# A change to a kernel

A Trainium2 kernel in raw Bass. Each change is traced through the code before it is run; then its result is given, and at the end why.

## The inputs

From the reference program:

~~~python
kernel_name = 'mk_sandwich_d2_jaxref_r8_1e046e'
~~~

The reference program's inputs, by name, type and shape:

~~~text
L0_attn_x: float32 [2, 512, 256]
L0_attn_wq: float32 [256, 256]
L0_attn_wk: float32 [64, 256]
L0_attn_wv: float32 [64, 256]
L0_attn_wo: float32 [256, 256]
L0_ffn_W1: float32 [1024, 256]
L0_ffn_W2: float32 [256, 1024]
L0_ffn_W3: float32 [1024, 256]
L1_attn_Wk: float32 [256, 256]
L1_attn_bk: float32 [256]
L1_attn_Wv: float32 [256, 256]
L1_attn_bv: float32 [256]
L1_attn_Wr: float32 [256, 256]
L1_attn_br: float32 [256]
L1_attn_Wo: float32 [256, 256]
L1_attn_bo: float32 [256]
L1_attn_tmk: float32 [256]
L1_attn_tmv: float32 [256]
L1_attn_tmr: float32 [256]
L1_attn_u: float32 [256]
L1_attn_w: float32 [256]
L1_ffn_gate_w: float32 [256, 32]
L1_ffn_wg: float32 [32, 256, 96]
L1_ffn_wu: float32 [32, 256, 96]
L1_ffn_wd: float32 [32, 96, 256]
L1_ffn_sg: float32 [256, 704]
L1_ffn_su: float32 [256, 704]
L1_ffn_sd: float32 [704, 256]
L1_ffn_seg: float32 [256, 1]
~~~

## The kernel

This version passes the check below. Parts that the changes do not touch are left out, as marked.

~~~python
from contextlib import ExitStack, contextmanager
import numpy as np
import concourse.bass as bass
from concourse import mybir
F32 = mybir.dt.float32
F32R = mybir.dt.float32r
BF16 = mybir.dt.bfloat16
U32 = mybir.dt.uint32
I32 = mybir.dt.int32
ALU = mybir.AluOpType
ACT = mybir.ActivationFunctionType
AX = mybir.AxisListType
P = 128
D = 256
DC = D // P
B, T = 2, 512
N = B * T
TILES = N // P
TPB = T // P
# ... lines 20 to 38 left out
TMR, TMK, TMV, UK, WD, BK, BV, BR = range(8)
# ... lines 40 to 43 left out
class Chain:
    def __init__(self, eng, sem):
        self.eng, self.sem, self.n, self.off = eng, sem, 0, 0
    def step(self, ins):
        ins.then_inc(self.sem, 1)
        self.n += 1
        return ins
    def settle(self):
        self.eng.wait_ge(self.sem, self.off + self.n)
    @contextmanager
    def loop(self, count, per):
        before = self.n
        with self.eng.Fori(0, count) as i:
# ... lines 57 to 60 left out
def need(eng, sem, value):
    if not isinstance(value, int) or value > 0:
        eng.wait_ge(sem, value)
def sandwich_kernel(nc, x, consts, wq, wk, wv, wo, w1, w3, w2, mix_w, vecs, bo, route_w, moe_w,
                    select, out):
    ctx = ExitStack()
    with ctx:
        def sem(name):
            return ctx.enter_context(nc.semaphore(name))
        at = [(nc.sbuf_base + 31) // 32 * 32]
        SIZE = {F32: 4, F32R: 4, BF16: 2, U32: 4, I32: 4}
        def sb(name, shape, dt):
            size = int(np.prod(shape[1:])) * SIZE[dt]
            t = nc.alloc_sbuf_tensor_at(name, shape, dt, offset=at[0])
            at[0] += (size + 31) // 32 * 32
            assert at[0] <= nc.sbuf_usable_end, (name, at[0])
            return t
        xa = sb("xa", [P, TILES, D], F32)
        xb = sb("xb", [P, TILES, D], F32)
# ... lines 80 to 83 left out
        ones = sb("ones", [P, P], F32)
# ... lines 85 to 89 left out
        before = sb("before", [P, P], BF16)
        onesb = sb("onesb", [P, P], BF16)
        pad = sb("pad", [P, XW], F32)
        halfneg = sb("halfneg", [P, TILES], F32)
        st6 = sb("st6", [P, TILES, 6], F32)
        mv = sb("mv", [P, TILES, 2], F32)
        ve = sb("ve", [P, TILES], F32)
        rstd = sb("rstd", [P, TILES], F32)
# ... lines 98 to 101 left out
        nmr = sb("nmr", [P, TILES], F32)
        nmrz = sb("nmrz", [P, TILES], F32)
# ... lines 104 to 109 left out
        w2lo = sb("w2lo", [P, HC, D], F32R)
        att_at = at[0]
        att = sb("att", [P, NG * TPB * 32], F32)
        vec = sb("vec", [P, 8, DC], F32)
# ... lines 114 to 119 stand in the diff
            at[0] = start
            made = [sb(*w) for w in wanted]
            return made, at[0]
        region = at[0]
# ... lines 124 to 148 left out
        (cols_hi, cols_lo, rows, h_hi, h_lo), end = place(
            half_q, ("cols_hi", [P, DC, N], F32R), ("cols_lo", [P, DC, N], F32R),
            ("rows", [P, TILES, XW], F32), ("h_hi", [P, 2, T], F32R), ("h_lo", [P, 2, T], F32R))
# ... lines 152 to 164 left out
        (gate_hi, gate_lo, bo_sb), end = place(
            end, ("gate_hi", [P, DC, RW], F32R), ("gate_lo", [P, DC, RW], F32R),
            ("bo_sb", [P, D], F32))
        (logits, top8, topi, topf, wtop, wsum, eq, mask), end = place(
            end, ("logits", [P, TILES, RW], F32), ("top8", [P, TILES, 8], F32),
            ("topi", [P, TILES, 8], U32), ("topf", [P, TILES, 8], F32),
            ("wtop", [P, TILES, TOPK + 1], F32), ("wsum", [P, TILES, 2], F32),
            ("eq", [P, TPB, TOPK, E], F32), ("mask", [P, TILES, E], BF16))
        (nb0, nb1, in0, in1, ex0, jump, lim0, own, onesE, pos, late, destf, dest), end = place(
# ... lines 174 to 177 left out
            ("destf", [P, TPB, TOPK], F32), ("dest", [P, TILES, TOPK], U32))
        (idn, placi, placf, thri, thr, blki, blk, blkA, blkB, etab, ids), end = place(
            end, ("idn", [P, TILES, TOPK], I32), ("placi", [P, 2 * BLOCKS], I32),
# ... lines 181 to 205 left out
        (ycomb,), _ = place(wgu_at, ("ycomb", [P, TILES, TOPK, D], F32))
        (diag,), _ = place(half_q, ("diag", [P, len(SUMMED), TOPK, P], F32))
        (decay, gain), _ = place(att_at, ("decay", [P, DC, T], F32), ("gain", [P, DC, T], F32))
        (num, den), _ = place(wsg_at, ("num", [P, DC, T], F32), ("den", [P, DC, T], F32))
        def chunk(c, part):
            return schunk0[:, 0, part, :] if c == 0 else schunks[:, c - 1, part, :]
        ps = ctx.enter_context(nc.psum_tensor("ps", [P, 8, 512], F32))
# ... lines 213 to 225 left out
        s_dve = sem("vector_order")
# ... lines 227 to 271 left out
        s_tail = sem("routing_weights_and_vectors_loaded")
# ... lines 273 to 280 left out
        rows_ready = sem("rows_ready")
        nmr_ready = sem("row_shifts_ready")
# ... lines 283 to 299 left out
        proj_k = sem("key_projection_done")
        proj_v = sem("value_projection_done")
        proj_r = sem("receptance_projection_done")
        k_read = sem("key_projection_read")
        gain_done = sem("gain_ready")
        v_read = sem("value_projection_read")
# ... lines 306 to 312 stand in the diff
        route_ex = sem("routing_exponent_ready")
        route_exp = sem("routing_exp_done")
        s_ids = sem("token_ids_ready")
# ... lines 316 to 343 left out
        yc_in = [sem(f"slots_loaded_{i}") for i in range(TILES)]
# ... lines 345 to 348 left out
        zs_done = sem("shared_rows_scaled")
# ... lines 350 to 361 left out
        ORDER = (("cols", 0), ("rows", 2), ("values", 0), ("cols", 1), ("rows", 3),
                 ("values", 1), ("cols", 2), ("rows", 4), ("values", 2), ("cols", 3),
                 ("rows", 5), ("values", 3), ("next", 0), ("cols", 4), ("next", 1))
        def slots(body):
            for n in range(SLOTS):
                body(n, n % 2, n // 2)
        def lane(rg, rows):
# ... lines 369 to 374 stand in the diff
            return k if b == 0 and turn < 2 else 4 + 2 * b + k
        TURNS = {(0, 0): 0, (1, 0): 1, (0, 1): 2, (1, 1): 3, (3, 0): 4, (3, 1): 5}
        ALL_TURNS = {(0, 0): 0, (1, 0): 1, (0, 1): 2, (1, 1): 3, (2, 0): 4, (2, 1): 5,
# ... lines 378 to 381 left out
        def z_bank(part, b):
            return 2 if part == 0 and b == 0 else 4 if part == 3 else 4 + 2 * b
        def z_tile(part, b, t):
            return ps[:, z_bank(part, b) + t // 2, (t % 2) * D:(t % 2 + 1) * D]
# ... lines 386 to 394 left out
        def _(sp):
# ... lines 396 to 406 left out
            sp.dma_start(vec[:, :, :], vecs).then_inc(s_vec, 16)
# ... lines 408 to 419 left out
            def load_k(b, first, last):
                sp.wait_ge(k_spilled, 32 * (b + 1))
                for rg in range(2):
                    for j in range(2):
                        sp.dma_start(
                            k_all[64 * rg + 16 * j:64 * rg + 16 * j + 16,
                                  (b * NKV + first) * T:(b * NKV + last) * T].bitcast(F32)
                            .rearrange("r (k t) -> r k t", t=T),
                            k_dram[j, :, b * T:(b + 1) * T]
                            .rearrange("(r k) t -> r k t", k=NKV)[:, first:last, :])\
                            .then_inc(k_rest if first else k_in[b], 16)
# ... lines 431 to 456 left out
            def slot(n, par, pair):
# ... lines 458 to 490 left out
            sp.dma_start(gate_raw[:, :, :], route_w.rearrange("(k p) o -> p k o", p=P))\
                .then_inc(s_tail, 16)
            sp.dma_start(iota[:, :], consts[:, 3 * P:3 * P + E]).then_inc(s_tail, 16)
            sp.dma_start(bo_sb[:, :], bo.to_broadcast((P, D))).then_inc(s_tail, 16)
            sp.wait_ge(s_pad, 3)
            for n in range(6):
                sp.dma_start(
                    x_sorted[n * 8 * P:(n + 1) * 8 * P, :].rearrange("(b p) f -> p b f", p=P),
                    pad[:, :].unsqueeze(1).to_broadcast((P, 8, XW))).then_inc(s_sorted, 16)
# ... lines 500 to 516 left out
            sp.wait_ge(wkv_lo, DC * B)
# ... lines 518 to 523 left out
            sp.wait_ge(x_scattered, 16 * TOPK * TILES)
            for i in range(BLOCKS):
# ... lines 526 to 528 left out
                for n, first in enumerate(first_rows(i)):
                    sp.dma_start(xblk[half(n), i % XR, :], x_sorted[first:first + HB, :])\
# ... lines 531 to 545 left out
        def _(pool):
# ... lines 547 to 549 left out
            none = zero[:, :, :].to_broadcast((P, 2, 2 * TPB))
# ... lines 551 to 555 left out
            pool.memset(ones[:], 1.0).then_inc(s_ready, 1)
# ... lines 557 to 564 left out
            def power(n):
# ... lines 566 to 568 left out
                pool.tensor_tensor(rstd[:, h], ve[:, h], halfneg[:, h], ALU.pow)\
# ... lines 570 to 584 left out
            for width in (1, 2, 4):
# ... lines 586 to 588 left out
                ins = pool.tensor_tensor(b4[:, :, 1], a4[:, :, 0], a4[:, :, 1], ALU.subtract)
# ... lines 590 to 596 left out
            pool.tensor_tensor(w2lo[:, :, :], w2b[:, :, :], w2hi[:, :, :].bitcast(F32),
                               ALU.subtract).then_inc(butterfly, 1)
# ... lines 599 to 602 left out
            def hide(par, first, last, column, width):
                tiles = probs[:, par, first:last, :].rearrange("p u (b c) -> p (u b) c", c=width)
# ... lines 605 to 608 left out
            def slot(n, par, pair):
# ... lines 610 to 615 left out
                if has(n, 0):
# ... lines 617 to 622 left out
                    pool.tensor_tensor(m3[:, par, :, 1, :], pairs,
                                       m3[:, par, :, 0, :].bitcast(F32),
                                       ALU.subtract).then_inc(msplit, 1)
# ... lines 626 to 632 left out
                if after in (0, 1):
                    pool.wait_ge(w2_hi_done, 2)
                    c = slice(after * HC // 2, (after + 1) * HC // 2)
                    pool.tensor_tensor(w2lo[:, c, :], w2a[:, c, :], w2hi[:, c, :].bitcast(F32),
                                       ALU.subtract).then_inc(w2_lo_done, 1)
                if after in (3, 4):
                    raw, hi, lo = ((w1raw, w1hi, w1lo), (w3raw, w3hi, w3lo))[after - 3]
                    pool.wait_ge(w13_hi, after - 2)
                    for k in range(DC):
                        pool.tensor_tensor(lo[:, k, :], raw[:, k, :], hi[:, k, :].bitcast(F32),
                                           ALU.subtract).then_inc(w13_lo, 1)
# ... lines 644 to 653 left out
            pool.tensor_tensor(rwlo[:, :, :, :], rwraw[:, :, :, :], rwhi[:, :, :, :].bitcast(F32),
                               ALU.subtract).then_inc(rw_lo, 1)
            pool.wait_ge(s_tail, 48)
            chain.step(pool.tensor_copy(gate_hi[:, :, :], gate_raw[:, :, :]))
            chain.settle()
            pool.tensor_tensor(gate_lo[:, :, :], gate_raw[:, :, :], gate_hi[:, :, :].bitcast(F32),
                               ALU.subtract).then_inc(gate_split, 1)
            pool.iota(idn[:, :, :], [[P * TOPK, TILES], [1, TOPK]], base=0,
# ... lines 662 to 671 left out
            def mix_low(b, q):
                for k in range(DC):
                    pool.wait_ge(mix_hi, (3 * b + q) * DC + k + 1)
                    pool.tensor_tensor(m_lo[:, q, k, :], mixed[:, (3 * b + q) % 2, k, :],
                                       m_hi[:, q, k, :].bitcast(F32), ALU.subtract)\
                        .then_inc(mix_lo, 1)
            def chunk_low(c):
                pool.wait_ge(m_hi_ready, c + 1)
                pool.tensor_tensor(chunk(c, 1), sraw[:, c % 2, :], chunk(c, 0).bitcast(F32),
                                   ALU.subtract).then_inc(m_lo_ready, 1)
            def scatter(u):
                pool.wait_ge(dest_ready, u // TPB + 1)
                pool.wait_ge(dest_cols, u // TPB + 1)
                for j in range(TOPK):
                    pool.indirect_dma_start(
                        out=x_sorted, out_offset=bass.IndirectOffsetOnAxis(
                            ap=dest[:, u, j:j + 1], axis=0),
                        in_=rows[:, u, :], in_offset=None).then_inc(x_scattered, 16)
            power(6)
            power(7)
            for q in range(3):
                mix_low(0, q)
# ... lines 694 to 703 stand in the diff
            for c in range(3, SHARED):
                chunk_low(c)
            pool.wait_ge(s_sorted, 6 * 16)
            scatter(0)
# ... lines 708 to 710 left out
            for u in range(2, TILES):
# ... lines 712 to 722 left out
        def _(dve):
            chain = Chain(dve, s_dve)
            def rows_of_batch(b):
                h = slice(b * TPB, (b + 1) * TPB)
                dve.wait_ge(ln_rstd, b + 1)
                chain.step(dve.scalar_tensor_tensor(nmr[:, h], mv[:, h, 0], -1.0, rstd[:, h],
# ... lines 729 to 732 left out
                for t in range(TPB):
                    u = b * TPB + t
                    dve.tensor_scalar(xn0[:, t, :], xa[:, u, :], rstd[:, u:u + 1], nmr[:, u:u + 1],
                                      ALU.mult, ALU.add).then_inc(ln_rows, 1)
            def cols_low(b):
                cs = slice(b * T, (b + 1) * T)
                for k in range(DC):
                    dve.wait_ge(hi_done, 2 * b + k + 1)
                    dve.tensor_tensor(cols0_lo[:, k, cs], ps[:, 2 * b + k, :],
                                      cols0_hi[:, k, cs].bitcast(F32), ALU.subtract)\
# ... lines 743 to 770 left out
            for b in range(B):
# ... lines 772 to 774 left out
                dve.tensor_tensor(kparts[b][:, 1, :], ps[0:64, 2 * b, :],
                                  kparts[b][:, 0, :].bitcast(F32), ALU.subtract)\
                    .then_inc(k_split, 1)
                for m in range(DC):
                    dve.wait_ge(q_scaled, DC * b + m + 1)
                    dve.scalar_tensor_tensor(
                        qparts[b][:, 1, m, :], ps[:, 4 + 2 * b + m, :], qsc[:, 0:1],
                        qparts[b][:, 0, m, :].bitcast(F32), ALU.mult, ALU.subtract)\
                        .then_inc(q_split, 1)
            dve.wait_ge(s_vec, 16)
            chain.step(dve.tensor_tensor(so2[:, :], wsc[:, 3:4], wsc[:, 3:4], ALU.mult))
            for q, v in enumerate(MIXES):
# ... lines 787 to 794 stand in the diff
            def statistics(b, source):
                for t in range(TPB):
                    chain.step(dve.bn_stats(st6[:, b * TPB + t, :], source(t)))
                chain.settle()
                for t in range(TPB):
                    chain.step(dve.bn_aggr(mv[:, b * TPB + t, :], st6[:, b * TPB + t, :]))
                chain.settle()
            def out_stats(part, b):
                h = slice(b * TPB, (b + 1) * TPB)
                if part % 2 == 0:
# ... lines 805 to 821 stand in the diff
                else:
                    dve.tensor_scalar(ve[:, h], mv[:, h, 1], LN_EPS, None, ALU.add)\
                        .then_inc(ln_var, 1)
            def out_apply(part, b):
                old, new = ((xa, xb), (xb, xa))[part % 2]
                h = slice(b * TPB, (b + 1) * TPB)
                dve.wait_ge(ln_rstd, POWERS.index((part, b, 0)) + 3)
                if part == 0:
                    chain.step(dve.tensor_scalar(rstd[:, h], rstd[:, h], wsc[:, 3:4], None,
                                                 ALU.mult))
                    chain.settle()
                else:
                    dve.wait_ge(x_new, NORMS.index((part - 1, b)) + 1)
# ... lines 835 to 843 stand in the diff
                new = (xb, xa)[part % 2]
                h = slice(b * TPB, (b + 1) * TPB)
                dve.wait_ge(z_read, (NORMS.index((part, b)) + 1) * TPB)
                statistics(b, lambda t: new[:, b * TPB + t, :])
                dve.tensor_scalar(ve[:, h], mv[:, h, 1], LN_EPS, None, ALU.add)\
                    .then_inc(ln_var, 1)
            def in_shift(part, b):
                h = slice(b * TPB, (b + 1) * TPB)
# ... lines 852 to 857 stand in the diff
                dve.wait_ge(ln_rstd, POWERS.index((part, b, 1)) + 3)
                chain.step(dve.scalar_tensor_tensor(nmr[:, h], mv[:, h, 0], -1.0, rstd[:, h],
                                                    ALU.mult, ALU.mult))
                chain.settle()
                for t in range(b * TPB, (b + 1) * TPB):
                    dve.tensor_scalar(rows[:, t, 0:D], new[:, t, :], rstd[:, t:t + 1],
                                      nmr[:, t:t + 1], ALU.mult, ALU.add).then_inc(rows_ready, 1)
            def split_low(turn, b):
                for k in range(DC):
                    dve.wait_ge(cols_h, DC * TURNS[turn, b] + k + 1)
                    dve.tensor_tensor(cols_lo[:, k, b * T:(b + 1) * T],
                                      ps[:, col_bank(turn, b, k), :],
                                      cols_hi[:, k, b * T:(b + 1) * T].bitcast(F32),
                                      ALU.subtract).then_inc(cols_l, 1)
            def slot(n, par, pair):
                for u, (qt, hp, nh) in enumerate(ROWS):
# ... lines 874 to 898 left out
                    if u == DIV_AT and has(n, 4) and n % 2:
# ... lines 900 to 905 left out
                        for two in range(2):
                            at = (g - 1 + two) % 4 * 32
                            dve.tensor_tensor(
# ... lines 909 to 911 left out
                                rsum[:, :, :, two].unsqueeze(3).to_broadcast((P, TPB, GQ, HD)),
# ... lines 913 to 917 left out
                if n == NG + 1:
                    out_stats(0, 0)
                    out_apply(0, 0)
                if n == NG + 2:
                    in_apply(0, 0)
# ... lines 923 to 934 left out
            def hidden_low(u):
# ... lines 936 to 939 left out
                dve.tensor_tensor(h_lo[:, par, :], hf[:, par, :], h_hi[:, par, :].bitcast(F32),
                                  ALU.subtract).then_inc(h_lo_done, 1)
# ... lines 942 to 944 left out
            def mixes(b, q):
                for k in range(DC):
                    n = (3 * b + q) * DC + k
                    dve.wait_ge(mix_tmp, n + 1)
                    if n >= 2 * DC:
                        dve.wait_ge(mix_lo, n - 2 * DC + 1)
                    dve.scalar_tensor_tensor(
# ... lines 952 to 964 stand in the diff
                    dve.wait_ge(proj_v, 2 * b + m + 1)
# ... lines 966 to 971 stand in the diff
                    chain.step(dve.tensor_tensor_scan(num[:, m, :], decay[:, m, :],
                                                      num[:, m, :], 0.0, ALU.mult, ALU.add))
                    chain.settle()
                elif step <= 2:
                    part = slice((step - 1) * T // 2, step * T // 2)
                    chain.step(dve.reciprocal(gain[:, m, part], den[:, m, part]))
                elif step == 3:
                    chain.settle()
                    chain.step(dve.tensor_tensor(num[:, m, :], num[:, m, :], gain[:, m, :],
                                                 ALU.mult))
                    chain.settle()
                    dve.wait_ge(proj_r, 2 * b + m + 1)
                    dve.scalar_tensor_tensor(den[:, m, :], ps[:, 4 + 2 * b + m, :],
# ... lines 985 to 994 stand in the diff
                dve.memset(xT[:, :, 0:1], 0.0).then_inc(xt_zero, 1)
            dve.wait_ge(pv_done, NG)
            def block_constants():
                dve.wait_ge(s_const2, 7)
                chain.step(dve.memset(rows[:, :, D + TOPK:XW], 0.0))
# ... lines 1000 to 1009 left out
                chain.step(dve.tensor_copy(rows[:, :, D + TOPK + 1:D + 2 * TOPK + 1], idn[:, :, :]))
# ... lines 1011 to 1017 left out
            for u in range(B * HC - 2):
# ... lines 1019 to 1021 left out
                if u == 1:
                    out_stats(0, 1)
                if u == 2:
                    out_apply(0, 1)
                if u == 3:
                    in_apply(0, 1)
                if u == 5:
                    split_low(1, 1)
                if u == HC - 1:
                    out_stats(1, 0)
                if u == HC:
                    out_apply(1, 0)
# ... lines 1034 to 1041 stand in the diff
            hidden_low(B * HC - 2)
            mlp_gate(B * HC - 1)
            scan(0, 1, 0)
            hidden_low(B * HC - 1)
            scan(0, 0, 1)
            out_stats(1, 1)
            scan(0, 0, 2)
            out_apply(1, 1)
# ... lines 1050 to 1056 stand in the diff
                chain.step(dve.tensor_copy(
                    logits[:, h, :],
                    ps[:, 5 + 2 * b, 0:TPB * RW].rearrange("p (t c) -> p t c", c=RW)))
                chain.settle()
# ... lines 1061 to 1065 left out
                chain.step(dve.tensor_tensor(
                    wtop[:, h, 0:TOPK], top8[:, h, 0:TOPK],
                    top8[:, h, 0:1].to_broadcast((P, TPB, TOPK)), ALU.subtract))
# ... lines 1069 to 1074 left out
                chain.step(dve.tensor_tensor(
                    eq[:, :, :, :], iota[:, :].unsqueeze(1).unsqueeze(1).to_broadcast(shape),
                    topf[:, h, 0:TOPK].unsqueeze(3).to_broadcast(shape), ALU.is_equal))
# ... lines 1078 to 1081 left out
            def route_weights(b):
# ... lines 1083 to 1089 left out
                dve.tensor_tensor(
                    wtop[:, h, 0:TOPK], wtop[:, h, 0:TOPK],
                    wsum[:, h, 0:1].to_broadcast((P, TPB, TOPK)), ALU.mult).then_inc(w_ready, 1)
            def to_own(rank):
                chain.step(dve.scalar_tensor_tensor(
                    pos[:, :, :], rank, float(HB),
                    own[:, :].unsqueeze(1).to_broadcast((P, TPB, E)), ALU.is_lt, ALU.mult))
            def route_places(b):
# ... lines 1098 to 1102 left out
                chain.step(dve.tensor_tensor(
                    over[:, :, :], total.unsqueeze(2).to_broadcast((P, E, LIMITS)),
                    thr[:, :].unsqueeze(1).to_broadcast((P, E, LIMITS)), ALU.is_gt))
                if b == 1:
                    chain.step(dve.tensor_tensor(
                        late[:, :, :], rank, lim0[:, :].unsqueeze(1).to_broadcast(grid),
# ... lines 1109 to 1114 left out
                if b == 0:
# ... lines 1116 to 1120 left out
                    chain.step(dve.scalar_tensor_tensor(
                        ex0[:, :], in0[:, :], float(E - 1), nb0[:, :], ALU.add, ALU.subtract))
                    chain.settle()
                    chain.step(dve.tensor_tensor(own[:, :], iota[:, :], ex0[:, :], ALU.subtract))
# ... lines 1125 to 1127 left out
                    chain.step(dve.tensor_tensor(
                        late[:, :, :], pos[:, :, :], ex0[:, :].unsqueeze(1).to_broadcast(grid),
                        ALU.add))
                else:
                    chain.step(dve.tensor_tensor(nb1[:, :], nb1[:, :], nb0[:, :], ALU.subtract))
# ... lines 1133 to 1136 left out
                    chain.step(dve.tensor_tensor(jump[:, :], in1[:, :], nb1[:, :], ALU.subtract))
                    chain.settle()
                    chain.step(dve.tensor_tensor(jump[:, :], jump[:, :], in0[:, :],
                                                 ALU.subtract))
                    chain.settle()
                    chain.step(dve.tensor_tensor(
                        late[:, :, :], late[:, :, :],
                        jump[:, :].unsqueeze(1).to_broadcast(grid), ALU.mult))
                    chain.settle()
                    chain.step(dve.tensor_tensor(
                        late[:, :, :], late[:, :, :],
                        ex0[:, :].unsqueeze(1).to_broadcast(grid), ALU.add))
# ... lines 1149 to 1156 left out
                chain.step(dve.tensor_tensor(
                    eq[:, :, :, :], eq[:, :, :, :],
                    pos[:, :, :].unsqueeze(2).to_broadcast(shape), ALU.mult))
# ... lines 1160 to 1162 left out
                dve.tensor_copy(rows[:, h, D:D + TOPK], destf[:, :, :]).then_inc(dest_cols, 1)
# ... lines 1164 to 1182 left out
            def shared_gate(s):
                mlp_gate(B * HC + s)
            def shared_low(s):
                hidden_low(B * HC + s)
            def shared_unit(s):
                mlp_unit(B * HC + s)
            mixes(1, 0)
# ... lines 1190 to 1205 stand in the diff
            split_low(3, 0)
            scan(1, 0, 4)
            scan(1, 1, 3)
            route_top(0)
            scan(1, 1, 4)
            shared_gate(0)
# ... lines 1212 to 1228 stand in the diff
            route_weights(1)
            for s in range(7, 2 * SHARED):
                shared_unit(s)
            def block_in(i):
# ... lines 1233 to 1285 left out
            def last_rstd():
# ... lines 1287 to 1295 left out
                chain.step(dve.scalar_tensor_tensor(rstd[:, h], fault[:, :], 1.5, rough[:, :],
                                                    ALU.add, ALU.mult))
                chain.settle()
            def last_apply(b):
                h = slice(b * TPB, (b + 1) * TPB)
                dve.wait_ge(x_new, NORMS.index((2, b)) + 1)
                chain.step(dve.scalar_tensor_tensor(nmrz[:, h], mv[:, h, 0], -1.0, rstd[:, h],
                                                    ALU.mult, ALU.mult))
                for t in range(b * TPB, (b + 1) * TPB):
                    dve.scalar_tensor_tensor(xa[:, t, :], summed(t), rstd[:, t:t + 1],
                                             xb[:, t, :], ALU.mult, ALU.add).then_inc(z_read, 1)
            dve.wait_ge(zs_done, TILES)
# ... lines 1308 to 1325 left out
        def _(act):
            def ones_rows(b, rg):
                act.copy(k_all[64 * rg + KP:64 * rg + 64, b * NKV * T:(b + 1) * NKV * T]
                         .rearrange("r (n c) -> r n c", c=P),
                         ones[64 * rg + KP:64 * rg + 64, :].unsqueeze(1)
                         .to_broadcast((64 - KP, NKV * T // P, P))).then_inc(k_ones, 1)
# ... lines 1332 to 1365 left out
            def split_high(turn, b):
                for k in range(DC):
                    act.wait_ge(cols_full, DC * ALL_TURNS[turn, b] + k + 1)
                    act.copy(cols_hi[:, k, b * T:(b + 1) * T], ps[:, col_bank(turn, b, k), :])\
                        .then_inc(cols_h, 1)
            def shift(part, b):
                new = (xb, xa)[part % 2]
                act.wait_ge(rows_ready, (NORMS.index((part, b)) + 1) * TPB)
                for t in range(b * TPB, (b + 1) * TPB):
                    ins = act.activation(new[:, t, :], new[:, t, :], ACT.Identity,
                                         bias=nmrz[:, t:t + 1])
                ins.then_inc(x_new, 1)
            def slot(n, par, pair):
                for u in range(2 * CU):
                    if has(n, 2):
# ... lines 1381 to 1384 left out
                        act.activation(probs[:, par, u, :], ps[:, col_unit(g, u), :], ACT.Exp)\
# ... lines 1386 to 1424 left out
            def mixes(b, q):
                act.wait_ge(xt_ready, 2 * b + 2)
                at = (3 * b + q) % 2
                first = (3 * b + q) * DC
                for k in range(DC):
                    need(act, mix_done, first + k - 1)
                    act.mul(mix[:, k, :], xT[:, k, 0:T], omt[:, q, k:k + 1]).then_inc(mix_tmp, 1)
                if b >= 1:
                    act.wait_ge([proj_k, proj_v, proj_r][q], DC * b)
                for k in range(DC):
                    act.wait_ge(mix_done, first + k + 1)
# ... lines 1436 to 1440 left out
            def copy_logits(b):
                act.wait_ge(logit_cols, b + 1)
                if b >= 1:
                    act.wait_ge(route_mm, b)
# ... lines 1445 to 1454 stand in the diff
            def chunk_high(c):
                act.wait_ge(m_loaded[c % 2], c // 2 * 16 + 16)
                if c == 0:
# ... lines 1458 to 1461 left out
            def shared_rows(b):
                act.wait_ge(down_done, B * HC + SHARED * (b + 1))
                act.wait_ge(w_ready, b + 1)
                for t in range(TPB):
                    act.mul(xa[:, b * TPB + t, :], z_tile(3, b, t),
                            wsum[:, b * TPB + t, 1:2]).then_inc(zs_done, 1)
# ... lines 1468 to 1489 left out
            chunk_high(0)
            chunk_high(1)
            def route(b):
# ... lines 1493 to 1501 stand in the diff
            wkv_high(0, 0)
            columns(1)
            mixes(1, 0)
            mixes(1, 1)
            wkv_high(0, 1)
# ... lines 1507 to 1513 stand in the diff
            copy_logits(0)
            shift(1, 1)
            chunk_high(4)
            wkv_high(1, 1)
            route(0)
            def shared_unit(s):
                u = B * HC + s
                act.wait_ge(mul_done, u - 1)
                silu(u, 2 * (u % 2), u % 2)
                high(u, u % 2)
            shared_unit(0)
            chunk_high(5)
# ... lines 1526 to 1531 stand in the diff
            copy_logits(1)
            shared_unit(5)
            route(1)
            shared_rows(0)
            shared_unit(6)
            shift(2, 1)
            for s in range(7, 2 * SHARED):
                shared_unit(s)
# ... lines 1540 to 1575 left out
            act.activation(first_root[:, :], ones[:, 0:TPB], ACT.Sqrt)
            def last_shift(b):
                for t in range(b * TPB, (b + 1) * TPB):
                    act.wait_ge(z_read, 3 * TILES + t + 1)
                    ins = act.activation(xa[:, t, :], xa[:, t, :], ACT.Identity,
                                         bias=nmrz[:, t:t + 1])
# ... lines 1582 to 1588 left out
        def _(pe):
# ... lines 1590 to 1600 left out
            pe.matmul(ps[:, 7, 0:4], ones[:, :], asum[:, :], start=True, stop=True)\
# ... lines 1602 to 1677 left out
            def weighted(g, kt):
# ... lines 1679 to 1681 left out
                for h in range(GQ):
                    un, c = WHERE[kt, h]
                    mm = pe.matmul(ps[32 * h:32 * h + 32, 7, kt * P:T],
# ... lines 1685 to 1687 left out
                                   skip_group_check=True)
# ... lines 1689 to 1696 left out
            def rows_tile(b):
                return lambda t, k: rows[:, b * TPB + t, k * P:(k + 1) * P]
# ... lines 1699 to 1701 left out
            def out_product(b):
                pe.wait_ge(cols_l, DC * TURNS[0, b] + DC)
                for t in range(TPB):
                    ts = slice(b * T + t * P, b * T + (t + 1) * P)
                    for n, (k, c) in enumerate((k, c) for k in range(DC)
                                               for c in (cols_hi, cols_lo)):
                        mm = pe.matmul(z_tile(0, b, t), c[:, k, ts],
# ... lines 1709 to 1711 left out
            def three_passes(out, lhs_hi, lhs_lo, rhs_hi, rhs_lo, first, last):
                pe.matmul(out, lhs_hi, rhs_hi, start=first, stop=False)
                pe.matmul(out, lhs_lo, rhs_hi, start=False, stop=False)
                return pe.matmul(out, lhs_hi, rhs_lo, start=False, stop=last)
            def down(part, b, u, par, w_hi, w_lo, start):
                pe.wait_ge(h_lo_done, u + 1)
                for t in range(TPB):
                    ts = slice(t * P, (t + 1) * P)
                    pairs = ((h_hi, w_hi), (h_lo, w_hi), (h_hi, w_lo))
                    for n, (h, w) in enumerate(pairs):
                        mm = pe.matmul(z_tile(part, b, t), h[:, par, ts], w,
                                       start=start and n == 0 and t % 2 == 0, stop=False,
                                       skip_group_check=True)
                return mm
            def slot(n, par, pair):
                if n == 2:
                    pe.wait_ge(w2_hi_done, 1)
                if n == SLOTS - 1:
                    pe.wait_ge(rows_ready, TPB)
# ... lines 1731 to 1737 left out
                for what, u in ORDER:
                    if what == "rows" and has(n, 0):
# ... lines 1740 to 1746 left out
                    if what == "values" and has(n, 3):
                        weighted(n - 3, u)
                    if n == 1 and (what, u) == ("rows", 4):
# ... lines 1750 to 1758 left out
                    if n == NG and (what, u) == ("values", 1):
# ... lines 1760 to 1762 left out
                    if n == NG + 1 and (what, u) == ("values", 1):
                        out_product(0)
            def mlp_up(u):
# ... lines 1766 to 1768 left out
                for w, (hi, lo) in enumerate(((w1hi, w1lo), (w3hi, w3lo))):
                    need(pe, silu_done if w == 0 else mul_done, u - 1)
                    for k in range(DC):
                        mm = three_passes(ps[:, bank + w, :], hi[:, k, js], lo[:, k, js],
                                          cols_hi[:, k, cs], cols_lo[:, k, cs],
# ... lines 1774 to 1796 left out
            def keys(b):
                pe.wait_ge(rw_lo, 1)
                pe.wait_ge(xt_ready, 2 * b + 2)
                project(b, 0, 0, 4 + 2 * b, proj_k)
            def values(b):
                pe.wait_ge(k_read, 4 * b + 4)
                project(b, 1, 1, 4 + 2 * b, proj_v)
            def receptances(b):
# ... lines 1805 to 1810 stand in the diff
                    ts = slice(b * T + t * P, b * T + (t + 1) * P)
# ... lines 1812 to 1818 stand in the diff
                pe.wait_ge(gate_split, 1)
                pe.wait_ge(cols_l, DC * TURNS[3, b] + DC)
                cs = slice(b * T, (b + 1) * T)
                for k in range(DC):
                    mm = three_passes(ps[0:RW, 4 + 2 * b, :], gate_hi[:, k, :], gate_lo[:, k, :],
                                      cols_hi[:, k, cs], cols_lo[:, k, cs], k == 0, k == DC - 1)
# ... lines 1825 to 1831 left out
            def ranks(b):
# ... lines 1833 to 1836 left out
                pe.matmul(row, before[:, :], own, start=True, stop=False, skip_group_check=True)
                for t in range(b * TPB):
                    pe.matmul(row.rearrange("p (t e) -> p t e", e=E), onesb[:, :],
                              mask[:, t, :].unsqueeze(1).to_broadcast((P, TPB, E)),
                              start=False, stop=False, skip_group_check=True)
                for t in range(1, TPB):
                    pe.matmul(row[:, t * E:], onesb[:, :], own[:, 0:(TPB - t) * E],
                              start=False, stop=t == TPB - 1, skip_group_check=True)
                for t in range((b + 1) * TPB):
                    mm = pe.matmul(ps[:, 5 + 2 * b, 272:272 + E], onesb[:, :], mask[:, t, :],
                                   start=t == 0, stop=t == (b + 1) * TPB - 1,
                                   skip_group_check=True)
                mm.then_inc(rank_done, 1)
            def shared_up(s):
# ... lines 1851 to 1854 left out
                for w in range(2):
                    pe.wait_ge(silu_done if w == 0 else mul_done, u - 1)
                    for k in range(DC):
                        f = slice(w * D + k * P, w * D + (k + 1) * P)
                        mm = three_passes(ps[:, 2 * (u % 2) + w, :], chunk(c, 0)[:, f],
                                          chunk(c, 1)[:, f], cols_hi[:, k, cs],
                                          cols_lo[:, k, cs], k == 0, k == DC - 1)
                    mm.then_inc(up_u if w else up_g, 1)
            def shared_down(s):
# ... lines 1864 to 1867 left out
                if c == 0 and b == 1:
                    pe.wait_ge(zs_done, TPB)
# ... lines 1870 to 1904 left out
                pe.wait_ge(b_mul, i + 1)
                pe.transpose(ps[0:F, 6 + i % 2, 0:P], hb[:, i % 2, :], ident[:, :])\
                    .then_inc(bh_done, 1)
# ... lines 1908 to 1913 stand in the diff
                if i == BLOCKS - 1:
                    mm = pe.matmul(ps[:, 4 + i % 2, 0:D], hcol[0:F, i % 2, :], free,
                                   start=True, stop=True)
# ... lines 1917 to 1926 left out
            for u in range(1, B * HC):
# ... lines 1928 to 1931 left out
                if u == 10:
                    pe.wait_ge(rows_ready, 3 * TPB)
                    transposes(2, 0, rows_tile(0))
                mlp_down(u - 1)
                if u == 5:
                    pe.wait_ge(rows_ready, 2 * TPB)
# ... lines 1938 to 1940 left out
                if u == 13:
                    values(0)
                if u == 14:
                    mlp_up(B * HC - 1)
                    receptances(0)
            mlp_down(B * HC - 1)
# ... lines 1947 to 1957 stand in the diff
            ranks(0)
            mix_out(1)
            shared_up(1)
            shared_down(0)
# ... lines 1962 to 1965 left out
            pe.wait_ge(rows_ready, 6 * TPB)
# ... lines 1967 to 1977 left out
            for s in range(7, 2 * SHARED):
                shared_up(s)
                shared_down(s - 1)
            shared_down(2 * SHARED - 1)
# ... lines 1982 to 1988 stand in the diff
                    block_in(i)
                    if i % 4 == 0:
                        _, loaded = nc.values_load_multi_w_load_instructions(
# ... lines 1992 to 2008 left out
def kernel(**inputs):
# ... lines 2010 to 2025 left out
    had = _np.ones((1, 1), _np.float32)
# ... lines 2027 to 2030 left out
        _np.eye(P), hide, had, _np.tile(_np.arange(E), (P, 1))], axis=1)
    feature = _np.arange(MC * P)
    select = _np.zeros((P, MC * P), _np.float32)
    for part in range(3):
        of_expert = feature < E * F
        select[part * E + feature[of_expert] // F, feature[of_expert]] = 1.0
        select[3 * E + part, E * F:E * F + SF] = 1.0
# ... lines 2038 to 2068 left out
~~~

## The check

Each version is built for the chip and then run in the instruction-level simulator with its race detector on. The run must end, and the outputs must be finite and agree with the reference within bounds. A version can fail by a data race, a semaphore race, a deadlock, NaN or inf, wrong values, a read of memory that it has not written, or a refusal by the build. The simulator fills memory that was never written with NaN and refuses most reads of bytes that still belong to an earlier tile.

## Change 1, to the kernel above

~~~diff
--- before.py
+++ after.py
@@ -114,6 +114,7 @@
         omt = sb("omt", [P, 3, DC], F32)
         ubk = sb("ubk", [P, DC], F32)
         ubw = sb("ubw", [P, DC], F32)
+        wub = sb("wub", [P, DC], F32)
         nwd = sb("nwd", [P, DC], F32)
         so2 = sb("so2", [P, 1], F32)
         def place(start, *wanted):
@@ -306,7 +307,6 @@
         wkv_done = sem("wkv_ready")
         wkv_hi = sem("wkv_hi_ready")
         wkv_lo = sem("wkv_lo_ready")
-        z_biased = sem("z_biased")
         logit_cols = sem("routing_logits_as_columns")
         logit_copied = sem("routing_logits_copied")
         route_mm = sem("routing_logits_as_rows")
@@ -369,6 +369,11 @@
             return slice(64 * rg, 64 * rg + rows)
         def col_unit(g, u):
             return 4 + (2 * CU * g + u) % 3
+        def wkv_low(eng, b, m):
+            eng.wait_ge(wkv_hi, 2 * b + m + 1)
+            eng.tensor_tensor(cols_lo[:, m, b * T:(b + 1) * T], den[:, m, :],
+                              cols_hi[:, m, b * T:(b + 1) * T].bitcast(F32),
+                              ALU.subtract).then_inc(wkv_lo, 1)
         def has(n, lag):
             return 0 <= n - lag < NG
         def col_bank(turn, b, k):
@@ -694,10 +699,12 @@
             power(8)
             power(9)
             chunk_low(0)
+            wkv_low(pool, 0, 0)
             mix_low(1, 0)
             mix_low(1, 1)
+            wkv_low(pool, 0, 1)
+            mix_low(1, 2)
             chunk_low(1)
-            mix_low(1, 2)
             power(10)
             chunk_low(2)
             power(11)
@@ -787,8 +794,9 @@
                 chain.step(dve.tensor_scalar(omt[:, q, :], vec[:, v, :], -1.0, 1.0,
                                              ALU.mult, ALU.add))
             chain.step(dve.tensor_tensor(ubk[:, :], vec[:, UK, :], vec[:, BK, :], ALU.add))
-            chain.step(dve.tensor_scalar(nwd[:, :], vec[:, WD, :], -1.0, None, ALU.mult))
+            chain.step(dve.tensor_scalar(nwd[:, :], vec[:, WD, :], -2.0, None, ALU.mult))
             chain.settle()
+            chain.step(dve.tensor_tensor(wub[:, :], vec[:, WD, :], ubk[:, :], ALU.subtract))
             dve.wait_ge(s_w2, 32)
             dve.tensor_copy(hadr[:, :], had[:, :]).then_inc(w2_split, 1)
             chain.step(dve.tensor_tensor(ubw[:, :], ubk[:, :], vec[:, WD, :], ALU.subtract))
@@ -805,17 +813,7 @@
                     dve.wait_ge(z_done, part + b + 1)
                 elif part == 1:
                     dve.wait_ge(down_done, HC * (b + 1))
-                if part == 2:
-                    for pair in range(2):
-                        dve.tensor_tensor(
-                            rows[:, b * TPB + 2 * pair:b * TPB + 2 * pair + 2, 0:D],
-                            ps[:, z_bank(part, b) + pair, :].rearrange("p (t d) -> p t d", t=2),
-                            bo_sb[:, :].unsqueeze(1).to_broadcast((P, 2, D)), ALU.add)\
-                            .then_inc(z_biased, 1)
-                    dve.wait_ge(z_biased, 2 * b + 2)
-                    statistics(b, lambda t: rows[:, b * TPB + t, 0:D])
-                else:
-                    statistics(b, lambda t: z_tile(part, b, t))
+                statistics(b, lambda t: z_tile(part, b, t))
                 if part == 0:
                     dve.tensor_scalar(ve[:, h], mv[:, h, 1], so2[:, 0:1], LN_EPS,
                                       ALU.mult, ALU.add).then_inc(ln_var, 1)
@@ -835,9 +833,7 @@
                 chain.step(dve.scalar_tensor_tensor(nmrz[:, h], mv[:, h, 0], -1.0, rstd[:, h],
                                                     ALU.mult, ALU.mult))
                 for t in range(b * TPB, (b + 1) * TPB):
-                    z = (rows[:, t, 0:D] if part == 2
-                         else z_tile(part, b, t - b * TPB))
-                    dve.scalar_tensor_tensor(new[:, t, :], z, rstd[:, t:t + 1], old[:, t, :],
+                    dve.scalar_tensor_tensor(new[:, t, :], z_tile(part, b, t - b * TPB), rstd[:, t:t + 1], old[:, t, :],
                                              ALU.mult, ALU.add).then_inc(z_read, 1)
                 in_stats(part, b)
             def in_stats(part, b):
@@ -852,6 +848,11 @@
                 dve.wait_ge(ln_rstd, POWERS.index((part, b, 1)) + 3)
                 dve.scalar_tensor_tensor(nmr[:, h], mv[:, h, 0], -1.0, rstd[:, h],
                                          ALU.mult, ALU.mult).then_inc(nmr_ready, 1)
+            def in_half(b):
+                dve.wait_ge(nmr_ready, b + 1)
+                for t in range(b * TPB, b * TPB + TPB // 2):
+                    dve.tensor_scalar(rows[:, t, 0:D], xb[:, t, :], rstd[:, t:t + 1],
+                                      nmr[:, t:t + 1], ALU.mult, ALU.add).then_inc(rows_ready, 1)
             def in_apply(part, b):
                 new = (xb, xa)[part % 2]
                 h = slice(b * TPB, (b + 1) * TPB)
@@ -952,13 +953,6 @@
                         mixed[:, (3 * b + q) % 2, k, :], xT[:, k, 1:T + 1],
                         vec[:, MIXES[q], k:k + 1], mix[:, k, :], ALU.mult, ALU.add)\
                         .then_inc(mix_done, 1)
-            def read_keys(b):
-                for m in range(DC):
-                    dve.wait_ge(proj_k, 2 * b + m + 1)
-                    dve.tensor_scalar(decay[:, m, :], ps[:, 4 + 2 * b + m, :], ubk[:, m:m + 1],
-                                      vec[:, WD, m:m + 1], ALU.add, ALU.max).then_inc(k_read, 1)
-                    dve.tensor_scalar(gain[:, m, :], ps[:, 4 + 2 * b + m, :], ubw[:, m:m + 1],
-                                      0.0, ALU.add, ALU.min).then_inc(k_read, 1)
             def scan(b, m, step):
                 if step == 0:
                     dve.wait_ge(gain_done, 2 * b + m + 1)
@@ -966,6 +960,8 @@
                     dve.scalar_tensor_tensor(num[:, m, :], ps[:, 4 + 2 * b + m, :],
                                              vec[:, BV, m:m + 1], gain[:, m, :], ALU.add,
                                              ALU.mult).then_inc(v_read, 1)
+                    if b >= 1:
+                        dve.wait_ge(wkv_lo, DC * (b - 1) + m + 1)
                     chain.step(dve.tensor_tensor_scan(den[:, m, :], decay[:, m, :],
                                                       gain[:, m, :], 0.0, ALU.mult, ALU.add))
                     dve.wait_ge(v_read, 2 * b + m + 1)
@@ -985,10 +981,7 @@
                                              vec[:, BR, m:m + 1], num[:, m, :], ALU.add,
                                              ALU.mult).then_inc(wkv_done, 1)
                 else:
-                    dve.wait_ge(wkv_hi, 2 * b + m + 1)
-                    dve.tensor_tensor(cols_lo[:, m, b * T:(b + 1) * T], den[:, m, :],
-                                      cols_hi[:, m, b * T:(b + 1) * T].bitcast(F32),
-                                      ALU.subtract).then_inc(wkv_lo, 1)
+                    wkv_low(dve, b, m)
             def start_columns(b):
                 if b >= 1:
                     dve.wait_ge(mix_done, 3 * b * DC)
@@ -1034,8 +1027,6 @@
                     in_apply(1, 0)
                 if 9 <= u < 12:
                     mixes(0, u - 9)
-                if u == 12:
-                    read_keys(0)
             start_columns(1)
             mlp_gate(B * HC - 2)
             scan(0, 0, 0)
@@ -1050,7 +1041,6 @@
             scan(0, 0, 3)
             in_apply(1, 1)
             scan(0, 1, 1)
-            scan(0, 0, 4)
             def route_top(b):
                 h = slice(b * TPB, (b + 1) * TPB)
                 dve.wait_ge(route_mm, b + 1)
@@ -1190,16 +1180,14 @@
             scan(0, 1, 2)
             mixes(1, 1)
             scan(0, 1, 3)
-            read_keys(1)
-            scan(0, 1, 4)
             mixes(1, 2)
-            out_stats(2, 0)
             scan(1, 0, 0)
             scan(1, 1, 0)
+            out_stats(2, 0)
+            scan(1, 0, 1)
             out_apply(2, 0)
-            scan(1, 0, 1)
+            scan(1, 0, 2)
             in_shift(2, 0)
-            scan(1, 0, 2)
             scan(1, 0, 3)
             scan(1, 1, 1)
             scan(1, 1, 2)
@@ -1212,17 +1200,23 @@
             route_places(0)
             shared_low(0)
             out_stats(2, 1)
-            shared_unit(1)
+            shared_gate(1)
             out_apply(2, 1)
-            shared_unit(2)
-            in_apply(2, 1)
-            shared_unit(3)
+            shared_low(1)
+            shared_gate(2)
+            in_shift(2, 1)
+            in_half(1)
+            shared_low(2)
+            shared_gate(3)
             split_low(3, 1)
+            shared_low(3)
             route_weights(0)
-            shared_unit(4)
+            shared_gate(4)
             route_top(1)
-            shared_unit(5)
+            shared_low(4)
+            shared_gate(5)
             route_places(1)
+            shared_low(5)
             shared_gate(6)
             block_experts()
             shared_low(6)
@@ -1445,10 +1439,17 @@
                 act.copy(logits_t[:, :], ps[0:RW, 4 + 2 * b, :]).then_inc(logit_copied, 1)
             def exponents(b):
                 for m in range(DC):
+                    act.wait_ge(proj_k, 2 * b + m + 1)
+                    act.activation(decay[:, m, :], ps[:, 4 + 2 * b + m, :], ACT.Relu,
+                                   bias=ubw[:, m:m + 1]).then_inc(k_read, 1)
+                    act.activation(gain[:, m, :], ps[:, 4 + 2 * b + m, :], ACT.Relu,
+                                   bias=wub[:, m:m + 1], scale=-1.0).then_inc(k_read, 1)
+                for m in range(DC):
                     act.wait_ge(k_read, 4 * b + 2 * m + 2)
                     act.activation(decay[:, m, :], decay[:, m, :], ACT.Exp,
                                    bias=nwd[:, m:m + 1], scale=-1.0)
-                    act.activation(gain[:, m, :], gain[:, m, :], ACT.Exp).then_inc(gain_done, 1)
+                    act.activation(gain[:, m, :], gain[:, m, :], ACT.Exp, scale=-1.0)\
+                        .then_inc(gain_done, 1)
             def wkv_high(b, m):
                 act.wait_ge(wkv_done, 2 * b + m + 1)
                 act.copy(cols_hi[:, m, b * T:(b + 1) * T], den[:, m, :]).then_inc(wkv_hi, 1)
@@ -1493,9 +1494,9 @@
                 h = slice(b * TPB, (b + 1) * TPB)
                 act.wait_ge(route_ex, b + 1)
                 act.activation(wtop[:, h, :], wtop[:, h, :], ACT.Exp).then_inc(route_exp, 1)
-            def apply_rows(b):
-                act.wait_ge(nmr_ready, 1)
-                for t in range(b * TPB, (b + 1) * TPB):
+            def apply_rows(b, first):
+                act.wait_ge(nmr_ready, b + 1)
+                for t in range(b * TPB + first, (b + 1) * TPB):
                     act.activation(rows[:, t, 0:D], xb[:, t, :], ACT.Identity,
                                    bias=nmr[:, t:t + 1], scale=rstd[:, t:t + 1])\
                         .then_inc(rows_ready, 1)
@@ -1507,7 +1508,7 @@
             mixes(1, 2)
             exponents(1)
             chunk_high(2)
-            apply_rows(0)
+            apply_rows(0, 0)
             chunk_high(3)
             split_high(3, 0)
             wkv_high(1, 0)
@@ -1526,6 +1527,7 @@
             shared_unit(1)
             shift(2, 0)
             shared_unit(2)
+            apply_rows(1, TPB // 2)
             shared_unit(3)
             split_high(3, 1)
             shared_unit(4)
@@ -1805,6 +1807,11 @@
                 pe.wait_ge(v_read, 2 * b + 2)
                 project(b, 2, 2, 4 + 2 * b, proj_r)
             def mix_out(b):
+                pe.wait_ge(s_tail, 48)
+                for pair in range(2):
+                    pe.matmul(ps[:, z_bank(2, b) + pair, :].rearrange("p (t d) -> p t d", d=D),
+                              ones[0:1, :], bo_sb[0:1, :].unsqueeze(1).to_broadcast((1, 2, D)),
+                              start=True, stop=False, skip_group_check=True)
                 for k, t in [(0, 0), (0, 1), (0, 2), (0, 3), (1, 0), (1, 1), (1, 2), (1, 3)]:
                     if k == 0 and t % 2 == 0:
                         pe.wait_ge(wkv_lo, DC * b + t // 2 + 1)
@@ -1812,7 +1819,7 @@
                     pairs = ((cols_hi, rwhi), (cols_lo, rwhi), (cols_hi, rwlo))
                     for n, (c, w) in enumerate(pairs):
                         mm = pe.matmul(z_tile(2, b, t), c[:, k, ts], w[:, 3, k, :],
-                                       start=k == 0 and n == 0 and t % 2 == 0,
+                                       start=False,
                                        stop=k == DC - 1 and n == 2, skip_group_check=True)
                 mm.then_inc(z_done, 1)
             def logits_of(b):
@@ -1908,6 +1915,8 @@
             def block_down(i, e):
                 own, c = own_expert(i), i // 3
                 pe.wait_ge(bh_copied, i + 1)
+                if i == 0:
+                    pe.wait_ge(zs_done, TILES)
                 if i >= 2:
                     pe.wait_ge(by_ready, i - 1)
                 free = wd[0:F, bass.ds(e, 1), :].rearrange("p o d -> p (o d)")
@@ -1947,11 +1956,11 @@
             pe.wait_ge(rows_ready, 4 * TPB)
             transposes(2, 1, rows_tile(1))
             keys(1)
+            values(1)
             mix_out(0)
-            values(1)
+            receptances(1)
             pe.wait_ge(rows_ready, 5 * TPB)
             transposes(3, 0, rows_tile(0))
-            receptances(1)
             logits_of(0)
             logit_rows(0)
             shared_up(0)
@@ -1982,7 +1991,6 @@
             pe.wait_ge(etab_ready, 1)
             pe.wait_ge(s_wd, 16)
             pe.wait_ge(s_wgu, 64)
-            pe.wait_ge(zs_done, TILES)
             experts = {}
             for i in range(BLOCKS + 4):
                 if i < BLOCKS:
~~~

### Trace

1. Hunks in order.
 - New SBUF tile `wub` [P, 2] F32, placed before `so2`.
 - Semaphore `z_biased` removed; helper `wkv_low(eng, b, m)` added.
 - Pool takes `wkv_low` for batch 0; `chunk_low(1)` now follows `mix_low(1, 2)`.
 - DVE: `nwd` factor becomes -2, and `wub` is computed.
 - `out_stats` and `out_apply` read z from PSUM for part 2.
 - `in_half(b)` added; `read_keys` removed; `scan` step 0 gains a `wkv_lo` wait; step 4 calls the helper.
 - DVE call order is changed, and shared units are split into gate and low.
 - ACT `exponents` reads the keys from PSUM; `apply_rows(b, first)` also serves batch 1.
 - PE `mix_out` seeds banks with `bo_sb`; `values(1)` precedes `mix_out(0)`; `receptances(1)` precedes `transposes(3, 0)`; the `zs_done` wait moves to `block_down(0)`.

2. Algebra of the exponents. Old decay: exp(-max(k+ubk, wd) - wd). New: `Relu` with `ubw` = ubk - wd gives max(k+ubk, wd) - wd, and then scale -1 with bias -2wd gives exp(-max + wd - 2wd), which is the same. Old gain: exp(min(k+ubw, 0)). New: relu(-k + wd - ubk) = -min(k+ubw, 0), then exp with scale -1. Equal. The Trainium skill's ScalarE page gives func(scale*in + bias), so the operand forms match.

3. Does ACT read `ubw`, `wub` and `nwd` after their DVE writes, now that `k_read` no longer comes from DVE? `wub` follows a settle, so its `ubk` is complete. ACT waits `proj_k`, which follows PE, which follows Pool's split of the mixes, which follows DVE `mix_done`. Those DVE mixes come after later settles in `statistics` that count `wub` and `ubw`. Ordered. The Exp waits on `k_read` 4b+2m+2, both Relu increments of that m: 2 and 4 for b=0, 6 and 8 for b=1.

4. Can ACT overwrite decay and gain while batch 0 still uses them? ACT runs `wkv_high(0, 1)` before `exponents(1)`; it waits `wkv_done` 2, incremented in `scan(0, 1, 3)` after the settled num*gain. Every batch 0 decay and gain read is behind it. For b=0 the tiles overlay `att`, whose users precede the key projection in the attention phase. Closed by `wkv_done` and `proj_k`.

5. `wkv_low` on Pool: it waits `wkv_hi` 1 then 2, reads `den` and `cols_hi`, writes `cols_lo`. Can DVE overwrite `den` early? `scan(1, m, 0)` waits `wkv_lo` m+1 before the den scan: 1 then 2. Can DVE's own `wkv_lo` increments meet PE's waits for 1 and 2? DVE increments only in `scan(1, *, 4)`, after its own waits for both Pool increments. Counts 3 and 4 therefore follow. SP's wait at DC*B=4 still stands for all four.

6. Pool cycle? `wkv_low(0,0)` needs ACT's `wkv_high(0,0)`, which precedes `columns(1)` and `mixes(1,0)`. `wkv_low(0,1)` needs `scan(0,1,3)`, which follows DVE `mixes(1,1)`; those wait `mix_lo` 5 and 6 (n=8, 9), made in batch 0. DVE `mixes(1,2)` waits 7 and 8, from Pool `mix_low(1,0)`, ahead of `wkv_low(0,1)`. `mix_low(1,2)` follows ACT's `mixes(1,2)`, itself before `exponents(1)`. `power(10)` needs `out_stats(2,0)`, which needs `mix_out(0)`, which needs `wkv_lo` 2, earlier on Pool. No cycle.

7. `mix_out` bias matmul. `ones[0:1, :]` and `bo_sb[0:1, :]` are both F32 at partition 0, K=1, output 2x256 = 512 fp32, one bank. `start=True` clears and overwrites the whole bank, and later matmuls add with `start=False`, which matches the Trainium skill's PSUM page. `s_tail` 48 covers all three loads, `bo_sb` included. Each output row gets bo exactly once.

8. The bias matmul now comes before the `wkv_lo` wait: can it hit a bank still read? Batch 0 uses banks 4 and 5, where DVE reads receptances in `scan(0, m, 3)`. PE's preceding `values(1)` waits `k_read` 8; ACT makes that after `wkv_done` 2. Covered. Batch 1 uses 6 and 7, read by `scan(1,0,3)` and `scan(1,1,3)`. PE's preceding `ranks(0)` reads mask from `route_top(0)`, issued on DVE after `scan(1,1,3)`. The wait inside `ranks` is left out, but `ranks` cannot legitimately read that mask without it. Closed as far as printed.

9. z now lives longer in PSUM. Banks 4/5: the next printed PE writer is `transposes(3,0)` behind `rows_ready` 20, after `out_apply(2,0)` and ACT's rows. `receptances(1)` uses 6/7, and waits `v_read` 4. Banks 6/7: the batch 1 transposes wait `rows_ready` 24; shared up uses 0-3 and shared down 4/5. No collision in the printed lines.

10. `rows_ready` from two engines. Batch 1 adds two from DVE `in_half` and two from ACT `apply_rows(1, 2)`: 20+4 = 24. Can DVE's two help meet a wait at 20? `in_half` follows z of batch 1, made by PE after its own wait at 20, so no. `shift(2,1)` waits 24 before overwriting xb. `nmr_ready` is 1 then 2, waited as b+1 on both engines; it also carries rstd, since `in_shift` waited the power.

11. Shared units on DVE: gates 1..6 and lows 1..6 each appear once, alternating. `apply_rows(1, 2)` on ACT stands after `shared_unit(2)` and needs `in_shift(2,1)`, which follows `shared_gate(2)`: no cycle. `split_low(3,1)` now precedes `shared_low(3)`, so PE must issue `transposes(3,1)` before waiting for that low. Four omitted lines between `shared_down(0)` and the `rows_ready` wait fit units 2 and 3 with downs 1 and 2. `route_top(1)` before `shared_low(4)`, and `route_places(1)` before `shared_low(5)`, need the logits and ranks of batch 1 ahead of the matching downs; those PE lines are left out, so this stays open.

12. PE's `values(0)` at u == 13 now waits `k_read` 4 from ACT's `exponents(0)` instead of DVE. It would hang if ACT placed `exponents(0)` behind unit 14, whose up product follows on PE. That ACT loop is left out. Nothing printed puts it there.

13. `zs_done`: ACT reads z of part 3 in banks 4/5. `block_down(0)` writes bank 4 after the moved wait, and every later down is behind it on PE. The bh transposes use 6/7, behind `b_mul`. The omitted block-in PE lines are not judged.

14. Weighing. Algebra, counts, bank lifetimes and the WAR chain through `wkv_done` hold. The riskiest new access is the early bias matmul into banks 4-7; `k_read` 8 closes batch 0 and the mask dependence closes batch 1. The residual doubt is a deadlock from the new DVE order or ACT's key reads against unprinted PE and ACT order. The forecast is a pass, with a hang the leading alternative.

Verdict before the run: it passes the check (chance of passing: 66 in 100).

### Result

The version passed the check.

## Why change 1 passed

A near version failed with a data race:

~~~text
RaceCondition: Single-core race (core 0)
WRITE(den_186) without proper synchronization with prior op READ(den_186) which is Pool instruction #212, but this WRITE is only synchronized with Pool instructions through #211.
Prior Instruction I-1083 :  PL TensorTensor wait:S[wkv_hi_ready]>=2 out=[dt.float32r@cols_lo_115_set+1024:[[2048, 128], [1, 512]]] in=[dt.float32@den_186_set+512:[[1024, 128], [1, 512]], dt.float32@cols_hi_114_set+1024:[[2048, 128], [1, 512]]] op=AluOpType.subtract  update:S[wkv_lo_ready]++1
[cut]
~~~

From that version to this one:

~~~diff
--- before.py
+++ after.py
@@ -961,4 +961,6 @@
                                              vec[:, BV, m:m + 1], gain[:, m, :], ALU.add,
                                              ALU.mult).then_inc(v_read, 1)
+                    if b >= 1:
+                        dve.wait_ge(wkv_lo, DC * (b - 1) + m + 1)
                     chain.step(dve.tensor_tensor_scan(den[:, m, :], decay[:, m, :],
                                                       gain[:, m, :], 0.0, ALU.mult, ALU.add))
~~~

The weakest place is `den`. The change gives `wkv_low(pool, 0, 0)` and `wkv_low(pool, 0, 1)` the batch 0 reads of `den[:, m, :]`. Before it, DVE made them itself in `scan(0, m, 4)`, ahead of batch 1's scans in its own instruction stream.

Now `scan(1, m, 0)` on DVE overwrites `den[:, m, :]` that Pool may still be reading. `dve.wait_ge(wkv_lo, DC * (b - 1) + m + 1)` asks for 1, then 2, the increments Pool makes when those subtracts complete.

The near version differs only by lacking this wait. Its message names I-1083, the Pool subtract reading `den_186_set+512` after `S[wkv_hi_ready]>=2`: batch 0, m=1. The writer is cut from the message; it is likely the den scan of `scan(1, 1, 0)`. DVE was ordered with Pool through #211, and the read is #212. Instruction #211 is likely the last of `mix_low(1, 1)`, which stands directly before `wkv_low(pool, 0, 1)`. So the wait for 2 is the one the message proves necessary; omitting only the wait for 1 was not run.

The deciding rule, a write must be ordered after another engine's pending read, is the message's. The overview page of the Trainium skill likewise says engines order only through semaphores.

On a chip. No chip run of this version is shown, and a pass in the simulator leaves that open.

The trace in hindsight. The forecast was right. Step 5 decided it: it asked "Can DVE overwrite `den` early?" and closed on the `wkv_lo` wait, 1 then 2, the line whose absence raced. Step 14 ranked the bias matmul as riskiest, while the near run shows the `den` reuse failing once its wait is gone. Steps 3, 4, 8, 9, 10, 11, 12 and 13 rested partly on left-out lines: `project`, the `ranks` wait, `NORMS`, ACT's loop and the PE lines for shared units. The pass settles, for the simulator, the doubts left open in step 11 (DVE's new order against the shared downs) and step 12 (ACT's place for `exponents(0)`): neither deadlocks.

To carry over. When work that reads a reused buffer moves from the engine that rewrites it to another engine, check that each rewrite waits on the completion increment of the matching read or on a later increment that follows that completion, index by index.
